# A change to a kernel

A Trainium2 kernel in raw Bass for eight cores. Each change is traced through the code before it is run; then its result is given, and at the end why.

## The inputs

From the reference program:

~~~python
kernel_name = 'mk_macaron_d1_jaxref_r8_2299a0'
~~~

The reference program's inputs, by name, type and shape, before any split over the cores:

~~~text
L0_attn_x: float32 [4, 1024, 128]
L0_attn_Wq: float32 [128, 128]
L0_attn_bq: float32 [128]
L0_attn_Wk: float32 [128, 128]
L0_attn_bk: float32 [128]
L0_attn_Wv: float32 [128, 128]
L0_attn_bv: float32 [128]
L0_attn_Wo: float32 [128, 128]
L0_attn_bo: float32 [128]
L0_ffn_Wg: float32 [128, 8]
L0_ffn_bg: float32 [8]
L0_ffn_W1: float32 [8, 128, 512]
L0_ffn_b1: float32 [8, 512]
L0_ffn_W2: float32 [8, 512, 128]
L0_ffn_b2: float32 [8, 128]
~~~

## The kernel

This version passes the check below. Parts that the changes do not touch are left out, as marked.

~~~python
from contextlib import ExitStack
import numpy as np
import concourse.bass as bass
import concourse.mybir as mybir
F32 = mybir.dt.float32
F32R = mybir.dt.float32r
U32 = mybir.dt.uint32
ALU = mybir.AluOpType
ACT = mybir.ActivationFunctionType
AX = mybir.AxisListType
P = 128
D = 128
B, S = 4, 1024
CORES = 8
CORES_PER_SEQ = CORES // B
OWN = S // CORES_PER_SEQ
TILES = S // P
EPS = 1e-5
E = 8
F = 512
HC = F // P
CH = 512
CT = CH // P
W_RING = 4
H_RING = 2
C_RING = 4
SPLIT_AHEAD = 3
GATE_AT = 1
BIASES = E * HC + E
OWN_FIRST = HC + 1
BUSY_FFN = 4, 12
BUSY_LOGITS, BUSY_HIDDEN = 3, 2
BUSY = {("max", 0, OWN_FIRST): 5, ("turn_xn", 1): 7, ("project", 1): 3, ("turn_max",): 6}
BUSY |= {("max", 0, n): 2 for n in range(13, 16)} | {("max", 1, n): 1 if n % 4 else 3 for n in range(16)}
BUSY_DEN = 13
UNIT = 2
LAG = 2
H, DH = 16, 8
HG = 4
G = H // HG
SLOT = P // HG
ROWS = SLOT // DH
PARTS = ROWS - 1
SUM_ROW = 1
KT = S // P
QT = OWN // P
HALF = 512
PAIR = 2
RING = 7
QUERY, KEY, QUERY_SWAPPED, KEY_SWAPPED, VALUE = range(5)
MATS = 5
ATT_LOADS = 5 + G
SCALE = 1.0 / float(np.sqrt(DH))
C_ID, C_IOTA = 0, P
C_MB2 = P + CT * E
C_SLOT = C_MB2 + 1
C_END = C_SLOT + HG
def wait(eng, sem, n):
    if n > 0:
        eng.wait_ge(sem, n)
def three_pass(pe, out, lhs, rhs, start, stop, passes=range(3)):
    pairs = ((0, 0), (1, 0), (0, 1))
    for n in passes:
        a, b = pairs[n]
        ins = pe.matmul(out, lhs[a], rhs[b], start=start and n == 0, stop=stop and n == len(pairs) - 1)
    return ins
class Scope:
    def __init__(self, nc, ctx, tag):
        self.nc, self.ctx, self.tag = nc, ctx, tag
    def sb(self, name, shape, dt=F32):
        return self.ctx.enter_context(self.nc.sbuf_tensor(f"{self.tag}_{name}", shape, dt))
    def psum(self, name, shape):
        return self.ctx.enter_context(self.nc.psum_tensor(f"{self.tag}_{name}", shape, F32))
    def sem(self, name):
        return self.ctx.enter_context(self.nc.semaphore(f"{self.tag}_{name}"))
class Kept:
    def __init__(self, nc, ctx):
        k = Scope(nc, ctx, "kept")
        self.x_all = k.sb("x_all", [P, TILES * D])
        self.cst = k.sb("cst", [P, C_END])
        self.ident = self.cst[:, C_ID:C_ID + P]
        self.half_power = k.sb("half_power", [P, CT])
        self.w_hi = k.sb("w_hi", [P, E, 2 * F], F32R)
        self.w_lo = k.sb("w_lo", [P, E, 2 * F], F32R)
        self.wg = k.sb("wg", [P, E])
        self.bg_row = k.sb("bg_row", [1, E])
        self.ones_row = k.sb("ones_row", [1, P])
        self.b_col = k.sb("b_col", [P, BIASES])
        self.e_base = k.sb("e_base", [P, CT, E + 1])
        self.turned = k.sb("turned", [P, HG, S], F32R)
        self.xn_t = self.turned[:, 0:2, :]
        halves = self.turned[:, :, :].rearrange("p (n a) (b s) -> p n (a b) s", n=2, b=2)
        self.xn_keys, self.own_keys = halves[:, 0], halves[:, 1]
        self.region = k.sb("region", [P, W_RING * 2 * F])
        self.raw = [self.region[:, 0:OWN], self.region[:, OWN:OWN + S]]
        self.xn_others = self.region[:, 3 * F:4 * F]
        self.att_w_raw = self.region[:, (W_RING // 2) * 2 * F:][:, 0:MATS * D].rearrange("p (m d) -> p m d", m=MATS)
        self.att_w = [k.sb(f"att_w_{p}", [P, MATS, D], F32R) for p in ("hi", "lo")]
        self.wo = k.sb("wo", [P, G, D])
        self.b_qk = k.sb("b_qk", [P, MATS])
        self.b_v = k.sb("b_v", [1, D])
        self.b_o = k.sb("b_o", [P, D])
        self.rope = k.sb("rope", [P, 2, S])
        self.xn = k.sb("xn", [P, QT, D])
        self.att_stats = k.sb("att_stats", [P, QT, 6])
        self.att_mean_var = k.sb("att_mean_var", [P, QT, 2])
        self.att_var_eps = k.sb("att_var_eps", [P, QT])
        self.att_rstd = k.sb("att_rstd", [P, QT])
        self.high = [k.sb("high_q", [P, OWN], F32R), k.sb("high_k", [P, S], F32R)]
        self.low = [k.sb("low_q", [P, OWN], F32R), k.sb("low_k", [P, S], F32R)]
        self.first_query = k.sb("first_query", [P, OWN], F32R)
        self.neg_max_part = k.sb("neg_max_part", [P, 2, QT, HG])
        self.att_loaded = k.sem("att_loaded")
        self.att_w_split = k.sem("att_w_split")
        self.ln_step = k.sem("ln_step")
        self.var_ready = k.sem("var_ready")
        self.rstd_ready = k.sem("rstd_ready")
        self.xn_ready = k.sem("xn_ready")
        self.xhi_ready = k.sem("xhi_ready")
        self.xlo_ready = k.sem("xlo_ready")
        self.high_ready = [k.sem(f"high_ready{m}") for m in range(2)]
        self.sum_ready = [k.sem(f"sum_ready{m}") for m in range(2)]
        self.low_ready = [k.sem(f"low_ready{m}") for m in range(2)]
        self.first_filled = k.sem("first_filled")
        self.query_placed = [k.sem(f"query_placed{n}") for n in range(2)]
        self.own_placed = [k.sem(f"own_placed{j}") for j in range(HG)]
def part(h):
    return slice(h * OWN, (h + 1) * OWN)
def att_statistics(dve, kept, h):
    base = 2 * QT * h
    for t in range(QT):
        at = slice(h * OWN + t * P, h * OWN + (t + 1) * P)
        dve.bn_stats(kept.att_stats[:, t, :], kept.x_all[:, at]).then_inc(kept.ln_step, 1)
    dve.wait_ge(kept.ln_step, base + QT)
    for t in range(QT):
        dve.bn_aggr(kept.att_mean_var[:, t, :], kept.att_stats[:, t, :]).then_inc(kept.ln_step, 1)
    dve.wait_ge(kept.ln_step, base + 2 * QT)
    dve.tensor_scalar(kept.att_var_eps[:, :], kept.att_mean_var[:, :, 1], EPS, None, ALU.add).then_inc(kept.var_ready, 1)
def att_root(pool, kept, h):
    pool.wait_ge(kept.var_ready, h + 1)
    pool.tensor_tensor(kept.att_rstd[:, :], kept.att_var_eps[:, :], kept.half_power[:, :], ALU.pow).then_inc(kept.rstd_ready, 1)
def att_normalise(dve, kept, h):
    dve.wait_ge(kept.rstd_ready, h + 1)
    for t in range(QT):
        at = slice(h * OWN + t * P, h * OWN + (t + 1) * P)
        dve.tensor_scalar(kept.xn[:, t, :], kept.x_all[:, at], kept.att_mean_var[:, t, 0:1],
                          kept.att_rstd[:, t:t + 1], ALU.subtract, ALU.mult).then_inc(kept.xn_ready, 1)
def project(pe, kept, out, m, h):
    if h == 1:
        return pe.matmul(out, kept.att_w_raw[:, m, :], kept.xn_others, start=True, stop=True)
    return three_pass(pe, out, [w[:, m, :] for w in kept.att_w], [kept.xn_t[:, p, part(h)] for p in range(2)], True, True)
def rotate(dve, kept, m, h, made, swapped, filled, read):
    a, b = kept.low[m][:, part(h)].bitcast(F32), kept.raw[m][:, part(h)]
    high = kept.high[m][:, part(h)]
    for table, (out, bank, w) in enumerate(((a, made, m), (b, swapped, m + 2))):
        dve.wait_ge(*filled[table])
        dve.scalar_tensor_tensor(out, bank, kept.b_qk[:, w:w + 1], kept.rope[:, table, part(h)],
                                 ALU.add, ALU.mult).then_inc(read[table][0], 1)
    for sem, n in read:
        dve.wait_ge(sem, n)
    dve.tensor_tensor(high, a, b, ALU.add).then_inc(kept.high_ready[m], 1)
    dve.wait_ge(kept.high_ready[m], h + 1)
    dve.tensor_tensor(b, a, b, ALU.add).then_inc(kept.sum_ready[m], 1)
    dve.wait_ge(kept.sum_ready[m], h + 1)
    dve.tensor_tensor(kept.low[m][:, part(h)], b, high.bitcast(F32), ALU.subtract).then_inc(kept.low_ready[m], 1)
def keep_busy(pe, out, left, right, n):
    for _ in range(n):
        pe.matmul(out, left, right, start=True, stop=True)
def slot_rows(kept, n):
    return kept.cst[:, C_SLOT:C_SLOT + HG].unsqueeze(2).to_broadcast([P, HG, n])
def place_queries(sp, kept, out, g, done):
    rows = slice(g * P // ROWS, (g + 1) * P // ROWS)
    for r, p in enumerate((kept.high, kept.high, kept.low)):
        sp.dma_start(out[r::ROWS, :].bitcast(F32), p[QUERY][rows, :].bitcast(F32)).then_inc(done, 16)
def place_keys(sp, kept, out, g, j, h, done, low_waited=None):
    rows = slice((g * HG + j) * DH, (g * HG + j + 1) * DH)
    for r, p in ((0, kept.high), (2, kept.high), (1, kept.low)):
        if p is kept.low and low_waited is not None:
            sp.wait_ge(*low_waited)
        sp.dma_start(out[j * SLOT + r:(j + 1) * SLOT:ROWS, j, :].bitcast(F32),
                     p[KEY][rows, part(h)].bitcast(F32)).then_inc(done, 16)
def ffn_phase(nc, tag, kept, n_tokens, ffn, first, c_dram, out_dram):
    NCH = n_tokens // CH
    LAST = NCH * E - 1
    x_all, ident, w_hi, w_lo, xn_t = kept.x_all, kept.ident, kept.w_hi, kept.w_lo, kept.xn_t
    iota = kept.cst[:, C_IOTA:C_IOTA + CT * E].rearrange("p (t e) -> p t e", e=E)
    with ExitStack() as ctx:
# ... lines 188 to 221 left out
        def own_bank(n):
            return h_ps[:, n, :] if n < HC else g_bank[:, :]
# ... lines 224 to 260 left out
        LOADS = 4
        FILLED = 4 * first
        t_uses = [("xn", -1), ("gate", -1)]
        for k in range(NCH):
            more = k + 1 < NCH
            t_uses += [("xn", k)] * more + [("gate", k)] * more + [("y", k)] * more
        t_uses += [("att_xn", NCH), ("att_key", NCH), ("att_query", NCH)] * first + [("y", NCH - 1)]
        def t_use(what, k):
            return t_uses.index((what, k))
        UNITS = HC // UNIT
        def unit(n):
            return slice(n * UNIT, (n + 1) * UNIT)
        def added(i):
            k, e = divmod(i, E)
            return k * (E - 1) + e
        def tokens(k):
            return slice(k * CH, (k + 1) * CH)
        def bodies(body):
            for k in range(NCH):
                body(k, first_chunk=k == 0, last=k == NCH - 1)
        block = ctx.enter_context(nc.Block())
        @block.sync
        def _(sp):
            def store_rows(k):
                sp.wait_ge(t_drained, t_use("gate", k - 1) + 1)
                sp.dma_start(c_dram[k], c_rows[:, :]).then_inc(c_stored, 16)
                sp.wait_ge(c_stored, 16 * (k + 1))
            def widen(i):
                k, e = divmod(i, E)
                if i >= C_RING:
                    sp.wait_ge(y_scaled, i - C_RING + 1)
                sp.dma_start(c_wide[:, i % C_RING, :], c_dram[k][e, :].partition_broadcast(P)).then_inc(c_copied[i % C_RING], 16)
# ... lines 293 to 333 left out
            else:
                store_rows(0)
                for i in range(E):
                    widen(i)
                sp.wait_ge(t_drained, t_use("y", 0) + 1)
                sp.dma_start(out_dram.rearrange("(t p) d -> p t d", p=P),
                             x_all[:, tokens(0)].rearrange("p (t d) -> p t d", d=D)).then_inc(stored, 16)
# ... lines 341 to 347 left out
                pool.memset(kept.ones_row[:, :], 1.0).then_inc(filled, 1)
                pool.memset(kept.first_query[:, :].bitcast(F32), 0.0).then_inc(kept.first_filled, 1)
                pool.wait_ge(filled, FILLED)
            def root(k):
                pool.wait_ge(var_ready, k + 1)
                pool.tensor_tensor(rstd[:, :], var_eps[:, :], kept.half_power[:, :], ALU.pow).then_inc(rstd_ready, 1)
            def exponential(k):
                pool.wait_ge(shift_ready, 2 * (k + 1))
                pool.tensor_tensor(e_logit[:, :, :], kept.e_base[:, :, :], shifted[:, :, :], ALU.pow).then_inc(exp_ready, 1)
            root(0)
            exponential(0)
            for k in range(1, NCH):
                root(k)
                exponential(k)
            if first:
                att_root(pool, kept, 0)
        @block.vector
        def _(dve):
            steps = [0]
            def step(ins):
                ins.then_inc(dve_step, 1)
                steps[0] += 1
            def settled():
                dve.wait_ge(dve_step, steps[0])
            def layernorm_stats(k):
                for t in range(CT):
                    step(dve.bn_stats(stats[:, t, :], x_all[:, k * CH + t * P:k * CH + (t + 1) * P]))
                settled()
                for t in range(CT):
                    step(dve.bn_aggr(mean_var[:, t, :], stats[:, t, :]))
                settled()
                dve.tensor_scalar(var_eps[:, :], mean_var[:, :, 1], EPS, None, ALU.add).then_inc(var_ready, 1)
            def layernorm_apply(k):
                dve.wait_ge(rstd_ready, k + 1)
                for t in range(CT):
                    dve.tensor_scalar(xn[:, t, :], x_all[:, k * CH + t * P:k * CH + (t + 1) * P], mean_var[:, t, 0:1],
                                      rstd[:, t:t + 1], ALU.subtract, ALU.mult).then_inc(xn_ready, 1)
            def transposed_low(k):
                dve.wait_ge(xhi_ready, k + 1)
                dve.tensor_tensor(xn_t[:, 1, tokens(k)], xn_whole[:, :], xn_t[:, 0, tokens(k)].bitcast(F32),
                                  ALU.subtract).then_inc(xlo_ready, 1)
            def wide(ap, n=E):
                return ap.unsqueeze(2).to_broadcast([P, CT, n])
            def gate_shift(k):
                dve.wait_ge(g_filled, k + 1)
                for t in range(CT):
                    step(dve.max(top[:, t, :], g_ps[:, t, :]))
                settled()
                dve.tensor_tensor(shifted[:, :, 0:E], g_ps[:, :, :], wide(top[:, :, 0]), ALU.subtract).then_inc(shift_ready, 1)
                dve.tensor_tensor(shifted[:, :, E], top[:, :, 1], top[:, :, 0], ALU.subtract).then_inc(shift_ready, 1)
            def gate_places(k):
                for t in range(CT):
                    step(dve.max_index(top_at[:, t, :], top[:, t, :], g_ps[:, t, :]))
                settled()
                dve.tensor_copy(top_atf[:, :, :], top_at[:, :, 0:2]).then_inc(logit_read, 1)
                dve.wait_ge(logit_read, k + 1)
                step(dve.tensor_tensor(hit[:, :, :, :], iota.unsqueeze(2).to_broadcast([P, CT, 2, E]),
                                       top_atf[:, :, :].unsqueeze(3).to_broadcast([P, CT, 2, E]), ALU.is_equal))
            def gate_weights(k):
                dve.wait_ge(exp_ready, k + 1)
                settled()
                step(dve.tensor_reduce(e_sum[:, :], e_logit[:, :, 0:E], AX.X, ALU.add))
                step(dve.tensor_scalar(e_two[:, :], e_logit[:, :, E], 1.0, None, ALU.add))
                step(dve.tensor_tensor(second_part[:, :, :], hit[:, :, 1, :], wide(e_logit[:, :, E]), ALU.mult))
                settled()
                step(dve.scalar_tensor_tensor(denominator[:, :], e_sum[:, :], 1e-8, e_two[:, :], ALU.mult, ALU.add))
                step(dve.tensor_tensor(numerator[:, :, :], hit[:, :, 0, :], second_part[:, :, :], ALU.add))
                settled()
                step(dve.reciprocal(reciprocal[:, :], denominator[:, :]))
                settled()
            def gate_combine(k):
                dve.tensor_tensor(comb[:, :, :], numerator[:, :, :], wide(reciprocal[:, :]), ALU.mult).then_inc(comb_ready, 1)
            def scale_result(i):
                k, e = divmod(i, E)
                dve.wait_ge(c_copied[i % C_RING], 16 * (i // C_RING + 1))
                dve.wait_ge(w2_done, i + 1)
                out = y_sum[:, k, :] if e == 0 else y_part[:, i % 2, :]
                dve.scalar_tensor_tensor(out, y_ps[:, i % 2, :], kept.b_col[:, E * HC + e:E * HC + e + 1],
                                         c_wide[:, i % C_RING, :], ALU.add, ALU.mult).then_inc(y_scaled, 1)
            def sum_result(i):
                k, e = divmod(i, E)
                if e == 0:
                    return
                dve.wait_ge(y_scaled, i + 1)
                wait(dve, y_added, added(i - 1))
                dve.tensor_tensor(y_sum[:, k, :], y_sum[:, k, :], y_part[:, i % 2, :], ALU.add).then_inc(y_added, 1)
            def hidden_low(i, n):
                dve.wait_ge(hi_ready, UNITS * i + (n + 1))
                wait(dve, w2_done, i - 1)
                c = unit(n)
                dve.tensor_tensor(h_lo[:, i % 2, c], h[:, i % H_RING, c], h_hi[:, i % 2, c].bitcast(F32),
                                  ALU.subtract).then_inc(lo_ready, 1)
            def add_result(k):
                n = t_use("y", k)
                dve.wait_ge(t_filled, n + 1)
                dve.tensor_tensor(x_all[:, tokens(k)], x_all[:, tokens(k)], t_ps[:, :], ALU.add).then_inc(t_drained, 1)
            def split(e):
                if e < SPLIT_AHEAD:
                    dve.wait_ge(w_high_act, e + 1)
                else:
                    dve.wait_ge(w_loaded[e % W_RING], 32 * (e // W_RING + 1))
                    dve.tensor_copy(w_hi[:, e, :], w_raw[:, e % W_RING, :]).then_inc(w_high, 1)
                    dve.wait_ge(w_high, e - SPLIT_AHEAD + 1)
                dve.tensor_tensor(w_lo[:, e, :], w_raw[:, e % W_RING, :], w_hi[:, e, :].bitcast(F32),
                                  ALU.subtract).then_inc(w_split, 1)
            if first:
                dve.wait_ge(x_first, 16)
            layernorm_stats(0)
            layernorm_apply(0)
            if first:
                split(0)
            transposed_low(0)
            if first:
                split(1)
            gate_shift(0)
            gate_places(0)
            if first:
                split(2)
            def body(k, first_chunk, last):
                for e in range(E):
                    i = k * E + e
                    if i > LAG + 1:
                        scale_result(i - LAG - 1)
                    if not first_chunk and e == LAG:
                        sum_result(i - LAG - 1)
                    if first and last and e == 5:
                        dve.wait_ge(kept.xhi_ready, 1)
                        dve.tensor_tensor(xn_t[:, 1, part(0)], t_ps[:, :], xn_t[:, 0, part(0)].bitcast(F32),
                                          ALU.subtract).then_inc(t_drained, 1)
                    if not last and e == 0:
                        if first:
                            dve.wait_ge(x_rest, 16)
                        layernorm_stats(k + 1)
                    if not last and e == 1:
                        layernorm_apply(k + 1)
                    if not last and e == 3:
                        transposed_low(k + 1)
                    if not last and e == 4:
                        gate_shift(k + 1)
                    for n in range(UNITS):
                        if i > 0:
                            hidden_low(i - 1, n)
                        if n == 0 and i > LAG + 1 and not (not first_chunk and e == LAG):
                            sum_result(i - LAG - 1)
                    if first_chunk and e == GATE_AT:
                        gate_weights(0)
                        gate_combine(0)
                    if i == LAG + 1:
                        scale_result(0)
                    if not first_chunk and e == 2:
                        add_result(k - 1)
                        if first and last:
                            dve.wait_ge(t_drained, t_use("y", k - 1) + 1)
                            att_statistics(dve, kept, 0)
                    if first and last and e == 3:
                        att_normalise(dve, kept, 0)
                    if first and last and e in (5, 6):
                        m, what = ((KEY, "att_key"), (QUERY, "att_query"))[e - 5]
                        n = t_use(what, NCH) + 1
                        rotate(dve, kept, m, 0, t_ps[:, :], g_bank[:, :], ((t_filled, n), (swapped_filled, e - 4)),
                               ((t_drained, n), (swapped_read, e - 4)))
                    if not last and e == 5:
                        gate_places(k + 1)
                    if not last and e == 6:
                        gate_weights(k + 1)
                        gate_combine(k + 1)
                    if first and first_chunk and e + SPLIT_AHEAD < E:
                        split(e + SPLIT_AHEAD)
                    if first and first_chunk and e + SPLIT_AHEAD == E:
                        dve.tensor_copy(kept.own_keys, slot_rows(kept, OWN)).then_inc(kept.first_filled, 1)
                    if first and not first_chunk and e == 0:
                        dve.wait_ge(kept.att_loaded, 16 * ATT_LOADS)
                        dve.tensor_copy(kept.att_w[0][:, :, :], kept.att_w_raw).then_inc(kept.att_w_split, 1)
                        dve.wait_ge(kept.att_w_split, 1)
                        dve.tensor_tensor(kept.att_w[1][:, :, :], kept.att_w_raw,
                                          kept.att_w[0][:, :, :].bitcast(F32), ALU.subtract).then_inc(kept.att_w_split, 1)
            bodies(body)
            def own_maximum(n):
                j, q = divmod(n, QT)
                dve.wait_ge(own_max_filled, n + 1)
                dve.tensor_reduce(kept.neg_max_part[:, 0, q, j:j + 1], own_bank(n), AX.X, ALU.max,
                                  negate=True).then_inc(own_max_read, 1)
            scale_result(LAST - 2)
            hidden_low(LAST, 0)
            sum_result(LAST - 2)
            hidden_low(LAST, 1)
            scale_result(LAST - 1)
            sum_result(LAST - 1)
            if first:
                for n in range(OWN_FIRST - 1):
                    own_maximum(n)
            scale_result(LAST)
            sum_result(LAST)
            if first:
                own_maximum(OWN_FIRST - 1)
            add_result(NCH - 1)
        @block.scalar
        def _(act):
            def transposed_high(k, n):
                act.wait_ge(t_filled, n + 1)
                wait(act, xlo_ready, k)
                wait(act, g_filled, k)
                act.activation(xn_whole[:, :], t_ps[:, :], ACT.Copy).then_inc(t_drained, 1)
                act.wait_ge(t_drained, n + 1)
                act.activation(xn_t[:, 0, tokens(k)], xn_whole[:, :], ACT.Copy).then_inc(xhi_ready, 1)
            def gate_out(k, n):
                act.wait_ge(t_filled, n + 1)
                wait(act, c_stored, 16 * k)
                act.activation(c_rows[:, :], t_ps[0:E, :], ACT.Copy, scale=0.5).then_inc(t_drained, 1)
            def gelu(k, e, n):
                i = k * E + e
                if i >= H_RING:
                    act.wait_ge(lo_ready, UNITS * (i - H_RING) + n + 1)
                for c in range(n * UNIT, (n + 1) * UNIT):
                    act.wait_ge(h_filled, first + HC * i + (c + 1))
                    act.activation(h[:, i % H_RING, c, :], h_ps[:, c, :], ACT.Gelu_apprx_tanh,
                                   bias=kept.b_col[:, e * HC + c:e * HC + c + 1]).then_inc(gelu_done, 1)
            def hidden_high(i, n):
                act.wait_ge(gelu_done, HC * i + (n + 1) * UNIT)
                wait(act, w2_done, i - 1)
                act.activation(h_hi[:, i % 2, unit(n)], h[:, i % H_RING, unit(n)], ACT.Copy).then_inc(hi_ready, 1)
            def weights_high(e):
                act.wait_ge(w_loaded[e % W_RING], 32)
                act.activation(w_hi[:, e, :], w_raw[:, e, :], ACT.Copy).then_inc(w_high_act, 1)
            if first:
                weights_high(0)
                act.wait_ge(h_filled, 1)
                act.activation(kept.b_col[:, :], h_ps[:, HC - 1, 0:BIASES], ACT.Copy).then_inc(b_ready, 1)
            transposed_high(0, t_use("xn", -1))
            if first:
                weights_high(1)
                act.wait_ge(b_ready, 1)
            def body(k, first_chunk, last):
                for e in range(E):
                    i = k * E + e
                    if not last and e == 3:
                        transposed_high(k + 1, t_use("xn", k))
                    for n in range(UNITS):
                        gelu(k, e, n)
                        if first and i == 0 and n == 0:
                            weights_high(2)
                        if first and last and (e, n) == (4, UNITS - 1):
                            act.wait_ge(t_filled, t_use("att_xn", NCH) + 1)
                            act.activation(xn_t[:, 0, part(0)], t_ps[:, :], ACT.Copy).then_inc(kept.xhi_ready, 1)
                        if i > 0:
                            hidden_high(i - 1, n)
                        if first_chunk and (e, n) == (GATE_AT + 1, 0):
                            gate_out(0, t_use("gate", -1))
                        if not last and (e, n) == (E - 1, UNITS - 1):
                            gate_out(k + 1, t_use("gate", k))
            bodies(body)
            for n in range(UNITS):
                hidden_high(LAST, n)
        @block.tensor
        def _(pe):
            def turn(n, ins_of):
                wait(pe, t_drained, n)
                for t in range(CT):
                    ins = ins_of(t)
                ins.then_inc(t_filled, 1)
            def turn_xn(k, n):
                def tile(t):
                    pe.wait_ge(xn_ready, CT * k + t + 1)
                    return pe.transpose(t_ps[:, t * P:(t + 1) * P], xn[:, t, :], ident)
                turn(n, tile)
            def logit_bias(k):
                wait(pe, logit_read, k)
                pe.matmul(g_ps[:, :, :], kept.ones_row[:, :], kept.bg_row[:, :].unsqueeze(1).to_broadcast([1, CT, E]),
                          start=True, stop=False)
            def logits(k, n):
                pe.wait_ge(t_drained, n + 1)
                for t in range(CT):
                    ins = pe.matmul(g_ps[:, t, :], xn_whole[:, t * P:(t + 1) * P], kept.wg[:, :], start=False, stop=t == CT - 1)
                ins.then_inc(g_filled, 1)
            def turn_gate(k, n):
                pe.wait_ge(comb_ready, k + 1)
                turn(n, lambda t: pe.transpose(t_ps[0:E, t * P:(t + 1) * P], comb[:, t, :], ident))
            def turn_result(k):
                pe.wait_ge(y_added, added(k * E + E - 1))
                turn(t_use("y", k), lambda t: pe.transpose(t_ps[:, t * P:(t + 1) * P], y_sum[:, k, t * P:(t + 1) * P], ident))
            def first_product(k, e):
                i = k * E + e
                def block(c, passes):
                    at = slice(c * P, (c + 1) * P)
                    return three_pass(pe, h_ps[:, c, :], [w_hi[:, e, at], w_lo[:, e, at]],
                                      [xn_t[:, p, tokens(k)] for p in range(2)], True, True, passes)
                ahead = range(UNIT if i == 0 else 0)
                for c in ahead:
                    block(c, range(2))
                if i == 0:
                    pe.wait_ge(xlo_ready, 1)
                for c in range(HC):
                    if i > 0:
                        pe.wait_ge(gelu_done, HC * i + (c + 1 - HC))
                    block(c, range(2, 3) if c in ahead else range(3)).then_inc(h_filled, 1)
            def second_product(i):
                e = i % E
                wait(pe, y_scaled, i - 1)
                for c in range(HC):
                    if c % UNIT == 0:
                        pe.wait_ge(lo_ready, UNITS * i + c // UNIT + 1)
                    at = slice(F + c * P, F + (c + 1) * P)
                    ins = three_pass(pe, y_ps[:, i % 2, :], [w_hi[:, e, at], w_lo[:, e, at]],
                                     [h_hi[:, i % 2, c, :], h_lo[:, i % 2, c, :]], c == 0, c == HC - 1)
                ins.then_inc(w2_done, 1)
            if first:
                pe.wait_ge(filled, FILLED)
                keep_busy(pe, h_ps[:, 0, :], kept.wo[:, 0, :], kept.wo[:, :, :].rearrange("p t c -> p (t c)"), BUSY_FFN[0])
                pe.wait_ge(loaded, 16 * LOADS + 16)
                pe.transpose(h_ps[:, HC - 1, 0:BIASES], b_rows[:, :], ident[0:BIASES, 0:BIASES]).then_inc(h_filled, 1)
            logit_bias(0)
            if not first:
                keep_busy(pe, h_ps[:, HC - 1, :], kept.w_hi[:, 0, 0:P], kept.w_hi[:, 0, 0:CH], BUSY_FFN[1])
            turn_xn(0, t_use("xn", -1))
            keep_busy(pe, h_ps[:, 0, :], kept.w_hi[:, 0, 0:P], kept.w_hi[:, 0, 0:CH], 0 if first else BUSY_LOGITS)
            logits(0, t_use("xn", -1))
            keep_busy(pe, h_ps[:, 0, :], kept.w_hi[:, 0, 0:P], kept.w_hi[:, 0, 0:CH], 0 if first else BUSY_HIDDEN)
            if first:
                pe.wait_ge(b_ready, 1)
            pe.wait_ge(xhi_ready, 1)
            def body(k, first_chunk, last):
                for e in range(E):
                    i = k * E + e
                    if first and first_chunk:
                        pe.wait_ge(w_split, e + 1)
                    if not first_chunk and e == 0:
                        pe.wait_ge(xlo_ready, k + 1)
                    first_product(k, e)
                    if first_chunk and e == GATE_AT + 1:
                        turn_gate(0, t_use("gate", -1))
                    if not last and e == E - 1:
                        turn_gate(k + 1, t_use("gate", k))
                    if not first_chunk and e == LAG:
                        turn_result(k - 1)
                    if first and last and e == 4:
                        pe.wait_ge(kept.xn_ready, QT)
                        turn(t_use("att_xn", NCH), lambda t: pe.transpose(t_ps[:, t * P:(t + 1) * P], kept.xn[:, t, :], ident))
                    if first and last and e in (5, 6):
                        m, what = ((KEY, "att_key"), (QUERY, "att_query"))[e - 5]
                        pe.wait_ge(kept.att_w_split, 2)
                        pe.wait_ge(t_drained, t_use(what, NCH))
                        wait(pe, logit_read, NCH)
                        wait(pe, swapped_read, e - 5)
                        project(pe, kept, t_ps[:, :], m, 0).then_inc(t_filled, 1)
                        project(pe, kept, g_bank[:, :], m + 2, 0).then_inc(swapped_filled, 1)
                    if i >= LAG:
                        second_product(i - LAG)
                    if not last and e == 2:
                        turn_xn(k + 1, t_use("xn", k))
                    if not last and e == 3:
                        logit_bias(k + 1)
                        logits(k + 1, t_use("xn", k))
            def own_maximum(n):
                j, q = divmod(n, QT)
                if n == 0:
                    pe.wait_ge(kept.query_placed[0], 16 * PARTS)
                    pe.wait_ge(gelu_done, HC * NCH * E)
                    pe.wait_ge(swapped_read, 2)
                if q == 0:
                    pe.wait_ge(kept.own_placed[j], 16 * PARTS)
                pe.matmul(own_bank(n), kept.first_query[:, q * P:(q + 1) * P], kept.own_keys[:, j, :],
                          start=True, stop=True).then_inc(own_max_filled, 1)
            bodies(body)
            second_product(LAST - 1)
            if first:
                for n in range(OWN_FIRST):
                    own_maximum(n)
            second_product(LAST)
            turn_result(NCH - 1)
def attention_phase(nc, tag, kept):
    x_all, ident = kept.x_all, kept.ident
    with ExitStack() as ctx:
        ph = Scope(nc, ctx, tag)
        BLOCKS = OWN // SLOT
        DEN_STEPS = 4
        query = [kept.first_query, ph.sb("query", [P, OWN], F32R)]
        query_max = ph.sb("query_max", [P, 2, OWN], F32R)
        key_more = ph.sb("key", [P, 4, HG, OWN], F32R)
        keys = [(kept.own_keys, key_more[:, 0]), (key_more[:, 1], key_more[:, 2]), (kept.xn_keys, key_more[:, 3])]
        value = ph.sb("value", [P, KT, H, SLOT])
        neg_max_part = kept.neg_max_part
        neg_max = ph.sb("neg_max", [P, QT, HG])
        max_cols = ph.sb("max_cols", [P, QT, P])
        prob = kept.region[:, :].rearrange("p (k j s) -> p k j s", k=2, j=HG)
        head_sum = ph.sb("head_sum", [P, 2, OWN])
        block_sum = ph.sb("block_sum", [P, BLOCKS, SLOT])
        den_r = ph.sb("den_r", [P, BLOCKS])
        den_back = ph.sb("den_back", [P, OWN])
        ring_ps = ph.psum("ring_ps", [P, RING, OWN])
        o_ps = ph.psum("o_ps", [P, OWN])
        query_filled = ph.sem("query_filled")
        others_filled = ph.sem("others_filled")
        filled = ph.sem("filled")
        key_filled = [ph.sem(f"key_filled{n}") for n in range(len(keys))]
        key_zeroed = ph.sem("key_zeroed")
        value_filled = ph.sem("value_filled")
        pro_filled = ph.sem("pro_filled")
        pro_drained = [ph.sem(f"pro_drained{n}") for n in range(RING)]
        own_placed, query_placed = kept.own_placed, kept.query_placed
        a_filled = ph.sem("a_filled")
        a_drained = ph.sem("a_drained")
        bo_added = ph.sem("bo_added")
        key_placed = [ph.sem(f"key_placed{j}") for j in range(HG)]
        max_joined = ph.sem("max_joined")
        max_ready = ph.sem("max_ready")
        s_filled = ph.sem("s_filled")
        exp_done = ph.sem("exp_done")
        o_done = ph.sem("o_done")
        sum_ready = ph.sem("sum_ready")
        den_step = ph.sem("den_step")
        out_added = ph.sem("out_added")
        head_scaled = ph.sem("head_scaled")
        out_done = ph.sem("out_done")
        UNITS = HG * QT * 2
        PAIRS = HG // PAIR
        POS = PAIRS * KT
        EXPS = PAIR * POS
        def unit(u):
            j, rest = divmod(u, 2 * QT)
            return j, rest // 2, rest % 2
        OWN_AFTER = OWN_FIRST + RING - 2
        start = [("max", 0, n) for n in range(OWN_FIRST, OWN_AFTER)] + [("turn_xn", 1)]
        start += [("project", 1), ("swapped", 1), ("value", 0), ("value", 1)] + [("max", 0, n) for n in range(OWN_AFTER, HG * QT)]
        start += [("max", 1, n) for n in range(HG * QT)] + [("turn_max",)]
        start_place = {u: n for n, u in enumerate(start)}
        def bank_of(u):
            return (start_place[u] - len(start)) % RING
        def start_bank(u):
            return ring_ps[:, bank_of(u), :]
        def start_drained(u):
            return pro_drained[bank_of(u)]
        def start_count(u):
            return sum(bank_of(v) == bank_of(u) for v in start[:start_place[u] + 1])
        def placed(t):
            return 16 * PARTS * (1, 2, 4, 6)[t]
        S_RING = RING // 2
        A_RING = RING - S_RING
        SUMS_AT = 1
        DEN_AT = range(2, 2 + DEN_STEPS)
        OUTPUT_AT, LAST_OUTPUT_AT = 9, POS - 1
        TURN_AT = POS - 2
        TURN, OUTPUT = UNITS, UNITS + 1
        a_uses = [[[] for p in range(POS)] for g in range(G)]
        coming = [(t, u) for t in range(1, G) for u in range(UNITS)]
        for g in range(G - 1):
            for p in range(POS):
                at_once = 3 - p % 2 if g == 0 and p < 12 else 2
                if g == G - 2 and not coming:
                    at_once = 0
                a_uses[g][p] = [coming.pop(0) for n in range(at_once)]
            a_uses[g][TURN_AT].append((g + 1, TURN))
            if g > 0:
                a_uses[g][OUTPUT_AT].append((g, OUTPUT))
        assert not coming
        EARLY = 2
        a_order = [use for g in range(G) for p in range(POS) for use in a_uses[g][p]]
        def place(t, u):
            return a_order.index((t, u))
        def a_bank(n):
            return ring_ps[:, n % A_RING, :]
        def s_bank(n):
            return ring_ps[:, A_RING + n % S_RING, :]
        WIDE = RING // PAIR
        def wide_bank(p):
            return ring_ps[:, p % WIDE * PAIR:(p % WIDE + 1) * PAIR, :]
        def out_tile(s, q):
            if s == G - 1:
                return ring_ps[:, q, 0:D]
            bank = a_bank(place(s + 1, OUTPUT)) if s < G - 2 else ring_ps[:, RING - 1, :]
            return bank[:, q * D:(q + 1) * D]
        def wait_output(eng, s):
            if s < G - 2:
                eng.wait_ge(a_filled, place(s + 1, OUTPUT) + 1)
            else:
                eng.wait_ge(out_done, s - (G - 2) + 1)
        block = ctx.enter_context(nc.Block())
        @block.sync
        def _(sp):
            sp.wait_ge(query_filled, 1)
            place_queries(sp, kept, query[1], 1, query_placed[1])
            sp.wait_ge(others_filled, 1)
            sp.wait_ge(kept.high_ready[KEY], 2)
            for j in range(HG):
                place_keys(sp, kept, keys[0][1], 0, j, 1, key_placed[j], (kept.low_ready[KEY], 2))
            sp.wait_ge(key_filled[1], 2)
# ... lines 833 to 863 left out
            def fill(out):
                pool.memset(out.bitcast(F32), 0.0).then_inc(key_zeroed, 1)
# ... lines 866 to 880 left out
        def _(dve):
            def start_maximum(h, n):
                u = ("max", h, n)
                j, q = divmod(n, QT)
                dve.wait_ge(pro_filled, start_place[u] + 1)
                dve.tensor_reduce(neg_max_part[:, h, q, j:j + 1], start_bank(u), AX.X, ALU.max,
                                  negate=True).then_inc(start_drained(u), 1)
            def maximum(t, u):
                n = place(t, u)
                if u == 0:
                    dve.wait_ge(max_ready, t)
                dve.wait_ge(a_filled, n + 1)
                j, q, h = unit(u)
                dve.tensor_reduce(neg_max_part[:, h, q, j:j + 1], a_bank(n), AX.X, ALU.max,
                                  negate=True).then_inc(a_drained, 1)
            cols = max_cols[:, :, :].rearrange("p q (j c) -> p q j c", c=SLOT)
            def max_columns(t):
                for out in (neg_max[:, :, :], cols[:, :, :, ROWS - 1].bitcast(F32R)):
                    dve.tensor_tensor(out, neg_max_part[:, 0], neg_max_part[:, 1], ALU.min).then_inc(max_joined, 1)
                dve.wait_ge(max_joined, 2 * (t + 1))
                dve.tensor_tensor(cols[:, :, :, 2 * ROWS - 1], neg_max[:, :, :], cols[:, :, :, ROWS - 1],
                                  ALU.subtract).then_inc(max_ready, 1)
            def queries_with_max(t, bank, drained):
                dve.tensor_tensor(query_max[:, t % 2, :], query[t % 2][:, :].bitcast(F32), bank, ALU.add).then_inc(drained, 1)
# ... lines 905 to 943 left out
            def add_output(bank, done):
                dve.wait_ge(bo_added, 1)
                dve.tensor_tensor(x_all[:, part(0)], x_all[:, part(0)], bank, ALU.add).then_inc(done, 1)
            for g in range(G):
                for p in range(POS):
                    for t, u in a_uses[g][p][EARLY if (g, p) == (0, 0) else 0:]:
                        n = place(t, u)
                        if u < UNITS:
                            maximum(t, u)
                        elif u == TURN:
                            dve.wait_ge(a_filled, n + 1)
                            queries_with_max(t, a_bank(n), a_drained)
                        else:
                            dve.wait_ge(a_filled, n + 1)
                            add_output(a_bank(n), a_drained)
                        if u == UNITS - 1:
                            dve.wait_ge(a_drained, place(t, u) + 1)
                            max_columns(t)
# ... lines 962 to 983 left out
            def take_values(h):
                u = ("value", h)
                act.wait_ge(pro_filled, start_place[u] + 1)
                act.wait_ge(value_filled, 2 * (h + 1))
                act.activation(value[:, h * QT:(h + 1) * QT, :, 0::ROWS],
                               start_bank(u).rearrange("p (t h d) -> p t h d", t=QT, h=H), ACT.Copy).then_inc(start_drained(u), 1)
# ... lines 990 to 993 left out
            def take_sums(s):
                act.wait_ge(o_done, KT * (s + 1))
                if s >= 2:
                    wait_output(act, s - 2)
                act.activation(head_sum[:, s % 2, :], o_ps[:, :], ACT.Copy).then_inc(sum_ready, 1)
# ... lines 999 to 1015 left out
        def _(pe):
            def busy(out, n):
                keep_busy(pe, out, kept.w_hi[:, 0, 0:P], kept.w_hi[:, 0, 0:OWN], n)
# ... lines 1019 to 1053 left out
            def maximum(t, u):
                n = place(t, u)
                j, q, h = unit(u)
                wait(pe, a_drained, n - A_RING + 1)
                if u == 0:
                    pe.wait_ge(query_placed[t % 2], 16 * PARTS * (t // 2 + 1))
                if (q, h) == (0, 0):
                    pe.wait_ge(key_placed[j], placed(t))
                pe.matmul(a_bank(n), query[t % 2][:, q * P:(q + 1) * P], keys[t % len(keys)][h][:, j, :],
                          start=True, stop=True).then_inc(a_filled, 1)
            def turn_max(t):
                n = place(t, TURN)
                wait(pe, a_drained, n - A_RING + 1)
                pe.wait_ge(max_ready, t + 1)
                for q in range(QT):
                    ins = pe.transpose(a_bank(n)[:, q * P:(q + 1) * P], max_cols[:, q, :], ident)
                ins.then_inc(a_filled, 1)
            def take(g, p, n):
                for t, u in a_uses[g][p][n:n + 1]:
                    if u < UNITS:
                        maximum(t, u)
                    elif u == TURN:
                        turn_max(t)
                    else:
                        output(t - 1)
# ... lines 1079 to 1095 left out
            def sums(g, k):
                pe.wait_ge(exp_done, g * EXPS + HG * (k + 1))
                if k == 0:
                    wait(pe, sum_ready, g)
                    if g == 0:
                        for h in range(2):
                            pe.wait_ge(start_drained(("value", h)), start_count(("value", h)))
                for j in range(HG):
                    ins = pe.matmul(o_ps[j * SLOT:(j + 1) * SLOT, :], value[:, k, g * HG + j, :], prob[:, k % 2, j, :],
                                    start=k == 0, stop=k == KT - 1)
                ins.then_inc(o_done, 1)
            def output(s):
                if s < G - 2:
                    pe.wait_ge(a_drained, place(s + 1, OUTPUT) - A_RING + 1)
                for q in range(QT):
                    pe.wait_ge(head_scaled, s + 1 + (q if s == G - 1 else 0))
                    ins = pe.matmul(out_tile(s, q), head_sum[:, s % 2, q * P:(q + 1) * P], kept.wo[:, s, :],
                                    start=True, stop=True)
                    if s == G - 1 or q == QT - 1:
                        ins.then_inc(out_done if s >= G - 2 else a_filled, 1)
# ... lines 1116 to 1140 left out
def program(nc, a, out):
    with ExitStack() as ctx:
        kept = Kept(nc, ctx)
        c_dram = [nc.dram_tensor(f"combine_weights{n}", (E, CH), F32, kind="Internal").ap() for n in range(3)]
        ffn_phase(nc, "ffn1", kept, S, a, True, c_dram[0:2], None)
        attention_phase(nc, "attn", kept)
        ffn_phase(nc, "ffn2", kept, OWN, a, False, c_dram[2:], out)
def constants():
    c = np.zeros((P, C_END), np.float32)
    c[:, C_ID:C_ID + P] = np.eye(P)
    c[:, C_IOTA:C_IOTA + CT * E] = np.tile(np.arange(E), CT)
    c[:, C_MB2] = np.arange(P) // E == 1
    c[:, C_SLOT:C_SLOT + HG] = np.arange(P)[:, None] // SLOT == np.arange(HG)
    return c
def token_order(core):
    return np.roll(np.arange(S), -OWN * (core % CORES_PER_SEQ))
def rotary_table(order):
    freq = 1.0 / 10000.0 ** (np.arange(0, DH, 2) / DH)
    freqs = np.concatenate((freq, freq))[::2]
    angle = order[None, :] * np.repeat(freqs, 2)[:, None]
    sign = np.where(np.arange(DH) % 2, 1, -1)[:, None]
    table = np.stack((np.cos(angle), sign * np.sin(angle)), axis=1)
    return np.tile(table, (H, 1, 1)).reshape(P, 2 * S).astype(np.float32)
def shared_arrays(inputs):
    a = {n: np.ascontiguousarray(inputs["L0_ffn_" + n]) for n in ("Wg", "bg", "W1", "b1", "W2", "b2")}
    swapped = np.arange(D) ^ 1
    q, k, v = (inputs["L0_attn_W" + n] for n in "qkv")
    a["W"] = np.stack((q, k, q[:, swapped], k[:, swapped], v))
    q, k, v = (inputs["L0_attn_b" + n] for n in "qkv")
    a["b_qk"] = np.stack((q, k, q[swapped], k[swapped], v), axis=1)
    a["b_v"] = np.ascontiguousarray(inputs["L0_attn_bv"])
    a["b_o"] = np.ascontiguousarray(inputs["L0_attn_bo"])
    a["Wo"] = np.ascontiguousarray(inputs["L0_attn_Wo"])
    a["constants"] = constants()
    return a
def core_arrays(x, core):
    order = token_order(core)
    return {"x": np.ascontiguousarray(x[core // CORES_PER_SEQ][order]), "rope": rotary_table(order)}
def kernel(**inputs):
# ... lines 1180 to 1185 left out
    args = {n: nc.dram_tensor(f"in_{n}", v.shape, mybir.dt.from_np(v.dtype), kind="ExternalInput").ap()
            for n, v in arrays[0].items()}
    out = nc.dram_tensor("out_0", (OWN, D), F32, kind="ExternalOutput").ap()
# ... lines 1189 to 1192 left out
~~~

## The check

Each version is built for the chip and then run in the instruction-level simulator with its race detector on. The run must end, and the outputs must be finite and agree with the reference within bounds. A version can fail by a data race, a semaphore race, a deadlock, NaN or inf, wrong values, a read of memory that it has not written, or a refusal by the build. The simulator fills memory that was never written with NaN and refuses most reads of bytes that still belong to an earlier tile.

## Change 1, to the kernel above

~~~diff
--- before.py
+++ after.py
@@ -25,7 +25,7 @@
 H_RING = 2
 C_RING = 4
 SPLIT_AHEAD = 3
-GATE_AT = 1
+GATE_AT = 2
 BIASES = E * HC + E
 OWN_FIRST = HC + 1
 BUSY_FFN = 4, 12
@@ -480,16 +480,16 @@
                         layernorm_stats(k + 1)
                     if not last and e == 1:
                         layernorm_apply(k + 1)
-                    if not last and e == 3:
+                    if not last and e == 4:
                         transposed_low(k + 1)
-                    if not last and e == 4:
+                    if not last and e == 5:
                         gate_shift(k + 1)
                     for n in range(UNITS):
                         if i > 0:
                             hidden_low(i - 1, n)
                         if n == 0 and i > LAG + 1 and not (not first_chunk and e == LAG):
                             sum_result(i - LAG - 1)
-                    if first_chunk and e == GATE_AT:
+                    if first_chunk and e == 1:
                         gate_weights(0)
                         gate_combine(0)
                     if i == LAG + 1:
@@ -508,7 +508,7 @@
                                ((t_drained, n), (swapped_read, e - 4)))
                     if not last and e == 5:
                         gate_places(k + 1)
-                    if not last and e == 6:
+                    if not last and e == 7:
                         gate_weights(k + 1)
                         gate_combine(k + 1)
                     if first and first_chunk and e + SPLIT_AHEAD < E:
@@ -580,7 +580,7 @@
             def body(k, first_chunk, last):
                 for e in range(E):
                     i = k * E + e
-                    if not last and e == 3:
+                    if not last and e == 4:
                         transposed_high(k + 1, t_use("xn", k))
                     for n in range(UNITS):
                         gelu(k, e, n)
@@ -593,8 +593,8 @@
                             hidden_high(i - 1, n)
                         if first_chunk and (e, n) == (GATE_AT + 1, 0):
                             gate_out(0, t_use("gate", -1))
-                        if not last and (e, n) == (E - 1, UNITS - 1):
-                            gate_out(k + 1, t_use("gate", k))
+                        if not first_chunk and (e, n) == (1, 0):
+                            gate_out(k, t_use("gate", k - 1))
             bodies(body)
             for n in range(UNITS):
                 hidden_high(LAST, n)
@@ -673,10 +673,8 @@
                     if not first_chunk and e == 0:
                         pe.wait_ge(xlo_ready, k + 1)
                     first_product(k, e)
-                    if first_chunk and e == GATE_AT + 1:
-                        turn_gate(0, t_use("gate", -1))
-                    if not last and e == E - 1:
-                        turn_gate(k + 1, t_use("gate", k))
+                    if not first_chunk and e == 0:
+                        turn_gate(k, t_use("gate", k - 1))
                     if not first_chunk and e == LAG:
                         turn_result(k - 1)
                     if first and last and e == 4:
@@ -692,9 +690,11 @@
                         project(pe, kept, g_bank[:, :], m + 2, 0).then_inc(swapped_filled, 1)
                     if i >= LAG:
                         second_product(i - LAG)
+                    if first_chunk and e == GATE_AT:
+                        turn_gate(0, t_use("gate", -1))
                     if not last and e == 2:
                         turn_xn(k + 1, t_use("xn", k))
-                    if not last and e == 3:
+                    if not last and e == 4:
                         logit_bias(k + 1)
                         logits(k + 1, t_use("xn", k))
             def own_maximum(n):
~~~

### Trace

1. The hunks in order.
 - `GATE_AT` 1→2: the constant feeds the ACT condition `(GATE_AT + 1, 0)` and the new PE condition `e == GATE_AT`.
 - DVE: `transposed_low(k+1)` moves from e 3 to 4 (`xn_t`, `xn_whole`, `xhi_ready`, `xlo_ready`); `gate_shift(k+1)` from 4 to 5 (`g_ps`, `top`, `shifted`, `g_filled`).
 - DVE: `gate_weights(0)`/`gate_combine(0)` take a literal e 1 (`comb`, `comb_ready`).
 - DVE: `gate_weights(k+1)`/`gate_combine(k+1)` move from e 6 to 7.
 - ACT: `transposed_high(k+1)` from e 3 to 4 (`t_ps`, `xn_whole`, `t_drained`).
 - ACT: `gate_out` of a later chunk moves from (7, 1) of chunk k-1 to (1, 0) of chunk k (`c_rows`, `t_drained`).
 - PE: `turn_gate` of a later chunk moves from the end of chunk k-1 to e 0 of chunk k (`t_ps`, `t_filled`).
 - PE: `turn_gate(0)` now follows `second_product(i - LAG)` in e `GATE_AT`; `logit_bias`/`logits` move from e 3 to 4 (`g_ps`, `g_filled`).

2. The order of uses of `t_ps`, from `t_uses` with `first` true and NCH = 1024/512 = 2: ("xn",-1)=0, ("gate",-1)=1, ("xn",0)=2, ("gate",0)=3, ("y",0)=4, att_xn=5, att_key=6, att_query=7, ("y",1)=8. The diff leaves this list alone. Each use waits `t_drained` >= its index before it writes, and its drainer waits `t_filled` >= index + 1. With `first` false, NCH = 1 and the list is xn 0, gate 1, y 2.

3. The DVE literal `e == 1` in chunk 0. `GATE_AT` was 1, so `gate_weights(0)` and `gate_combine(0)` stay where they were. `gate_weights` waits `exp_ready` >= 1, which comes from `exponential(0)` after `gate_shift(0)`. `comb_ready` reaches 1 at DVE e 1. No change here.

4. PE, chunk 0, first trips. At e 0, `first_product(0,0)` raises `h_filled` to 1 + 4 = 5 (the leading 1 is the bias transpose). At e 1 it reaches 9. At e 2, `first_product(0,2)` takes it to 13, gated by `gelu_done` >= 4·2 + c + 1 - 4, that is 5..8, met by ACT's e 1 gelus. Then `second_product(0)` runs, needing `lo_ready` >= 1 and 2; these come from DVE `hidden_low(0, n)` at e 1 after ACT `hidden_high(0, n)` at e 1. `y_scaled` is not awaited, since i - 1 = -1. PE reaches the new line `turn_gate(0, 1)` at e 2.

5. `turn_gate(0, 1)`: `pe.wait_ge(comb_ready, 1)` is met per step 3. `wait(pe, t_drained, 1)` is met by `transposed_high(0, 0)`, which ACT issues before its body. Four transposes go into `t_ps[0:E]`, and `t_filled` becomes 2. This closes cleanly.

6. The next PE lines in the same e 2: `if not last and e == 2: turn_xn(k + 1, t_use("xn", k))`, which is `turn_xn(1, 2)`. `turn` begins with `wait(pe, t_drained, 2)`. Question: who brings `t_drained` from 1 to 2, and can that engine get there before PE issues anything more?

7. The increments of `t_drained` in the printed code are `transposed_high`, `gate_out`, `add_result`, the DVE `tensor_tensor` at `first and last and e == 5`, and `rotate` through `(t_drained, n)`. `add_result(k-1)` needs `not first_chunk`, and the two attention uses need `last`, so all of those lie in chunk 1. `transposed_high(1, 2)` waits `t_filled` >= 3, which is the increment of the very `turn_xn` that is waiting. That leaves `gate_out(0, 1)` on ACT as the only candidate.

8. ACT's place for `gate_out(0, 1)`. The line is `if first_chunk and (e, n) == (GATE_AT + 1, 0)`, now (3, 0). In the same n loop it stands after `gelu(k, e, n)`. So ACT must first finish `gelu(0, 3, 0)`: i = 3 and the ring wait is `lo_ready` >= 2·(3-2) + 0 + 1 = 3, met by `hidden_low(1, 0)` at DVE e 2. Then for c = 0 it runs `act.wait_ge(h_filled, first + HC * i + (c + 1))` = 1 + 12 + 1 = 14.

9. `h_filled` stands at 13 after `first_product(0, 2)` (step 4). The 14th increment is block c = 0 of `first_product(0, 3)`, issued by PE at e 3, which follows `turn_xn(1, 2)` in program order. PE is held at `t_drained` >= 2. So PE waits for ACT's `gate_out(0)`, ACT waits for PE's `first_product(0, 3)`, and each stands before the other's release in its own stream. The waits are ordinary instructions in each engine's program; the Trainium skill's TensorE page allows only LDWEIGHTS to be pulled ahead, with MATMULs in program order, so the matmul at e 3 cannot pass this wait.

10. Comparison with the earlier constants, to check the counting. With `GATE_AT` = 1, `gate_out(0)` sat at ACT (2, 0) after `gelu(0, 2, 0)`, needing `h_filled` 1 + 8 + 2 = 11, which `first_product(0, 2)` provides before PE's `turn_xn(1, 2)`. `turn_gate(0)` stood at PE e 2 as well. The counts agree with a version that runs, and the moved ACT line alone closes the cycle.

11. Could the left-out lines break it? In `ffn_phase` the omitted ranges hold declarations, loads, and parts of SP and Pool. The printed SP code only waits on `t_drained`. An unseen increment of it from SP or Pool would upset every index in step 2. DVE meanwhile stops at `scale_result(0)` in e 3, which waits `c_copied[0]` >= 16; that needs `store_rows(0)`, which waits `t_drained` >= 2 too. It joins the same wait and releases nothing.

12. The remaining places, briefly.
 - `transposed_high(1)` at ACT e 4 would need PE e 2's `turn_xn` and would precede `logits(1)` at PE e 4, so that pair is ordered.
 - `gate_shift(1)` at DVE e 5 waits `g_filled` >= 2 from PE e 4, and `gate_places(1)` follows it in the same e.
 - `gate_combine(1)` at DVE e 7 precedes PE `turn_gate(1, 3)` at chunk 1 e 0, which waits `comb_ready` >= 2 and `t_drained` >= 3.
 - `gate_out(1, 3)` at ACT chunk 1 (1, 0) needs `first_product(1, 1)`, issued after `turn_gate(1)`; `turn_result(0)` at e 2 waits `t_drained` >= 4, which ACT gives at e 1.
 - These moves close, but execution does not reach them.

13. Second FFN alone: NCH = 1, so `last` is true, no `turn_xn` stands at e 2, and PE would go on to e 3. The cycle therefore belongs to the first FFN's chunk 0, which runs first.

14. Weighing. The cycle of steps 6 to 9 depends on no timing: PE at `t_drained` >= 2 with the value 1, ACT at `h_filled` >= 14 with the value 13. The accesses before it keep their earlier ordering; the only reordered one, `turn_gate(0)` behind `second_product(0)`, is covered by `comb_ready` and `t_drained`. The forecast is that the run stops in the first FFN with PE, ACT, DVE and SP all waiting.

Verdict before the run: it deadlocks (chance of passing: 2 in 100).

### Result

The version deadlocked.

~~~text
DeadlockException: Deadlock detected!
simulate(): machine quiescent with 9 timeline(s) still parked — deadlock:
  Core 0: PE waits for ACT, ACT waits for PE.
  Core 0: PE is stuck at I-892 (EventSemaphore, just before kernel.py:611): ffn1_t_drained (Sem137) is 1 and must be >= 2. ACT I-580 (Activation, kernel.py:556) would add 1, but comes 4 instructions after I-573, where ACT is stuck; 7 more instructions would add to it.
  Core 0: ACT is stuck at I-573 (Activation, kernel.py:563): ffn1_h_filled (Sem147) is 13 and must be >= 14. PE I-904 (Matmult, kernel.py:65) would add 1, but comes 8 instructions after I-892, where PE is stuck; 51 more instructions would add to it.
  Core 0: SP is stuck at I-74 (DMACopy, kernel.py:286): ffn1_t_drained (Sem137) is 1 and must be >= 2. ACT I-580 (Activation, kernel.py:556) would add 1, but comes 4 instructions after I-573, where ACT is stuck; 7 more instructions would add to it.
  Core 0: PL is stuck at I-156 (TensorTensor, kernel.py:356): ffn1_shift_ready (Sem141) is 2 and must be >= 4. DVE I-290 (TensorTensor, kernel.py:396) would add 1, but comes 24 instructions after I-252, where DVE is stuck; 1 more instruction would add to it.
  Core 0: DVE is stuck at I-252 (EventSemaphore, just before kernel.py:438): ffn1_hi_ready (Sem156) is 4 and must be >= 5. ACT I-578 (Activation, 
~~~

## Trying a fix

Steps 6 to 9 found this: PE I-892 is `turn_xn(1, 2)` at `t_drained` 1 of 2, and ACT I-573 is the gelu at `h_filled` 13 of 14. The `turn_xn` at e 2 must follow `first_product(0, 3)`, like its moved neighbours; the message is cut at DVE.

~~~diff
--- before.py
+++ after.py
@@ -693,5 +693,5 @@
                     if first_chunk and e == GATE_AT:
                         turn_gate(0, t_use("gate", -1))
-                    if not last and e == 2:
+                    if not last and e == 3:
                         turn_xn(k + 1, t_use("xn", k))
                     if not last and e == 4:
~~~

At e 3 PE issues `first_product(0, 3)` first, so `h_filled` passes 14, ACT reaches `gate_out(0)` and `t_drained` becomes 2. `turn_xn(1)` still precedes ACT's `transposed_high(1)` and PE's `logits(1)` at e 4. No total changes. The remaining risk is the left-out SP order around `store_rows(1)`, whose `gate_out(1)` now comes in chunk 1; it likely follows chunk 0's `widen` calls, so a pass is expected. Chance of passing: 84 in 100.

The patched version passed the check.

The run confirms that the deadlock is gone; the patched version was not run on a chip. The patch cures the cycle. The try says that `turn_xn` "must follow" `first_product(0, 3)`; that is one choice, since `gate_out(0)` at ACT (2, 1) would need only 13 (not run). The patch moves `turn_xn(1)` one trip later than the change had it. The forecast's SP order was a guess at left-out lines; the pass shows only that it does not block.

## Why change 1 failed

The rule is that each engine takes its waits in program order, so a drain must not stand behind work that the producer issues only after its own wait for that drain. It comes from the code's waits. Before the change `gate_out(0)` stood at (2, 0), where `gelu(0, 2, 0)` needs at most 11. A chip would hang too (not run): the debugging page of the Trainium skill lists unsatisfiable semaphore waits as a cause of hangs.

The trace in hindsight. Steps 6 to 9 decided it, and the cycle that they give holds.

Step 11 is false about DVE: "DVE meanwhile stops at `scale_result(0)` in e 3". At i = 3 the test `i > LAG + 1` fails, and `hidden_low(2, 0)` comes first, waiting for `hi_ready` >= 2·2 + 1 = 5. The message has DVE at I-252 with `hi_ready` 4, so DVE waits for ACT's `hidden_high(2, 0)` and not for `t_drained`. Step 14's list of waiting engines also leaves out Pool, which the message has at I-156. Step 2's rule that each drainer waits for `t_filled` does not hold for use 5: there ACT waits for `t_filled`, and the DVE subtraction that raises `t_drained` waits for `kept.xhi_ready`. Step 7 puts every use of `add_result` in chunk 1, but `add_result(NCH - 1)` stands after `bodies(body)`; it too comes after the stop. None of these points changes the cycle.

Step 11's dismissal of unseen increments rested on left-out lines; the message settles it, naming ACT I-580 as the next increment. Step 12's later moves were not reached in the failing run, but the patched version ran them, with `turn_xn(1)` at PE e 3 in place of e 2.

To carry over. When a change delays the step that drains a shared buffer on one engine, check that everything ahead of that drain in its stream can be supplied without the producer engine first passing its own wait for that drain.
